# Layer-normed state-space scan with gating, projection and gated residual output

A Trainium2 kernel in raw Bass, and a series of changes to it. Each change is traced through the code, then its result is given.

The kernel processes four segments of 1024 tokens; each segment has four groups of eight heads, so 128 units of softplus, decay and scan run through double-buffered `z_ps`, `e_sb`, `d_sb`, `a_sb` and `b_sb` slots. TensorE fills PSUM, ScalarE does Exp and Ln, VectorE does clamps, scans, masks and products, GpSimd does squares and residual updates, and the sync engine moves tokens. Within a group, work for the next segment (`p_` helpers) and for the previous segment (`e_` helpers) is slotted between the units. Counting semaphores order the engines: each wait names the count that a producer's completions must have reached. After the loop a tail finishes the last segment's four steps in PSUM banks that the loop has released, listed in `y_last` and `m_last`.

## The inputs

The reference program's inputs, by name, type and shape:

~~~text
L0_attn_x: float32 [2, 2048, 256]
L0_attn_Wx: float32 [256, 288]
L0_attn_Wg: float32 [256, 256]
L0_attn_bg: float32 [256]
L0_attn_Wo: float32 [256, 256]
L0_attn_A: float32 [32, 128]
L0_attn_Dp: float32 [32]
L0_ffn_weight: float32 [256, 256]
L0_ffn_bias: float32 [256]
~~~

## The kernel

This version passes the check below. Parts that the changes do not touch are left out, as marked.

~~~python
from contextlib import ExitStack
import concourse.bass as bass
import numpy as np
from concourse import mybir
F32 = mybir.dt.float32
BF16 = mybir.dt.bfloat16
ALU = mybir.AluOpType
ACT = mybir.ActivationFunctionType
AX_X = mybir.AxisListType.X
P = 128
BLK = 32
STEP = 256
SP_CLAMP = 40.0
LN_EPS = 1e-5
W_EPS = 1e-10
C_ID, C_MASK, C_EYE, C_KEEP, C_KEEP1, C_REP = 0, 128, 160, 192, 194, 196
C_COLS = C_REP + 256
def shape_constants(heads, dm):
    t = np.zeros((P, C_COLS), np.float32)
    row = np.arange(P)
    t[:, C_ID:C_ID + P] = np.eye(P)
    t[:, C_MASK:C_MASK + BLK] = row[:, None] % BLK == np.arange(BLK)
    t[:, C_EYE:C_EYE + heads] = (row[:, None] % heads == np.arange(heads)) & (row[:, None] < 3 * heads)
    t[:, C_KEEP] = np.where(row >= heads, -1.0, 0.0)
    t[:, C_KEEP + 1] = np.where(row >= 2 * heads, -1.0, 0.0)
    t[:, C_KEEP1] = np.where(row >= 1, -1.0, 0.0)
    t[:, C_KEEP1 + 1] = np.where(row >= 2, -1.0, 0.0)
    t[:heads, C_REP:C_REP + dm] = np.arange(dm) // (dm // heads) == np.arange(heads)[:, None]
    return t
def program(nc, x, Wx, Wg, bg, Wo, A, Dp, Wf, bf, consts, out):
    batch, length, DM = x.shape
    H, N = A.shape
    assert N == P and DM == 2 * P and H == 32 and Wx.shape[1] == 2 * N + H
    TOK = batch * length
    SEG = 1024
    SEGS = TOK // SEG
    SEGS_PER_ROW = length // SEG
    assert SEGS == 4 and SEGS_PER_ROW == 2
    HG = 8
    GROUPS = H // HG
    STEPS = SEG // STEP
    assert STEPS == GROUPS == 4
    TT = STEP // P
    TILES = SEG // P
    PARTS = 4
    NSTEPS = SEGS * STEPS
    K3 = 3 * H
    with ExitStack() as ctx:
        def sb(name, shape, dt=F32):
            return ctx.enter_context(nc.sbuf_tensor(name, shape, dt))
        def ps(name, shape):
            return ctx.enter_context(nc.psum_tensor(name, shape, F32))
        def sem(name):
            return ctx.enter_context(nc.semaphore(name))
# ... lines 55 to 92 left out
        SLOTS = SEGS * GROUPS + 1
# ... lines 94 to 118 left out
        def quarters(buf):
            flat = buf[:, :, :].rearrange("p a n -> p (a n)")
            return [flat[:, 512 * T:512 * T + 512] for T in range(STEPS)]
        def ring(s, k, i, more=0):
            if isinstance(k, int):
                first = STEP * (4 * s + 2 * k + i + more) % (3 * SEG)
                return slice(first, first + STEP)
            return bass.ds(STEP * (4 * s + i + more + 2 * k), STEP)
        def p_front(s, g):
            return s + 1 < SEGS and not (s + 2 == SEGS and isinstance(g, int) and g == GROUPS - 1)
        def cols_of(k, i):
            return bass.ds(STEP * (2 * k + i), STEP)
        def pairs(eng, s, groups):
            if s < 2:
                with eng.Fori(0, 2) as k:
                    groups(k)
            else:
                for k in range(2):
                    groups(k)
        halves = "p (t d) -> p t d"
        x_first = (xp[:, 0], xp[:, 1], xe[:, 0], xe[:, 1])
        xn_first = [q.rearrange(halves, t=TT) for q in quarters(e_sb)]
        xt_first = (m0[:, :], y_ps[:, :], m0[:, :], y_ps[:, :])
        proj_first = (m12[:, :, :], z_ps[:, 1, :].rearrange("p (a n) -> p a n", a=2)) * 2
        y_last = (y_ps[:, :], z_ps[:, 0, 0:512], z_ps[:, 1, 0:512], z_ps[:, 1, 512:1024])
        m_last = (z_ps[:, 0, 512:1024], m12[:, 0, :], m12[:, 1, :], m0[:, :])
        ym_last, ys_last, yfull_last, prod_last = quarters(e_sb), quarters(d_sb), quarters(a_sb), quarters(b_sb)
        xe_tail = hs[:, 0, 0, :].rearrange("p (a t d) -> p a t d", a=2, t=TT)
        w_in = [sem(f"w_in{i}") for i in range(9)]
        setup_v, setup_p, setup_pe, setup_a = sem("setup_v"), sem("setup_p"), sem("setup_pe"), sem("setup_a")
        z_ready, exp_done, ln_done = sem("z_ready"), sem("exp_done"), sem("ln_done")
        d_ready, a_ready, b_ready, h_ready = sem("d_ready"), sem("a_ready"), sem("b_ready"), sem("h_ready")
        carry_done, y_ready, y_masked, y_done = sem("carry_done"), sem("y_ready"), sem("y_masked"), sem("y_done")
        c_cur_ready = sem("c_cur_ready")
        y_halved = sem("y_halved")
        rows_copied, rows_left = sem("rows_copied"), sem("rows_left")
        x_in = [sem(f"x_in{i}") for i in range(4)]
        stat_done, aggr_done, vpe_done, rstd_done = sem("stat_done"), sem("aggr_done"), sem("vpe_done"), sem("rstd_done")
        xn_done, xt_ready, xnt_done, proj_ready = sem("xn_done"), sem("xt_ready"), sem("xnt_done"), sem("proj_ready")
        hi_done, res_done, mid_done, split_done = sem("hi_done"), sem("res_done"), sem("mid_done"), sem("split_done")
        xe_in = [sem("xe_in0"), sem("xe_in1")]
# ... lines 160 to 174 left out
        def _(sp):
            def load_p(T, i, wait):
                if wait:
                    sp.wait_ge(xn_done, T - 1)
                sp.dma_start(xp[:, i, :, :], x_rows[:, bass.ds(TT * T, TT), :]).then_inc(x_in[i], 16)
            def load_e(T, i, pair, wait):
                if wait:
                    sp.wait_ge(stored[i], 16 * pair)
                sp.dma_start(xe[:, i, :, :], x_rows[:, bass.ds(TT * T, TT), :]).then_inc(xe_in[i], 16)
            def store_e(T, i):
                sp.wait_ge(out_done, T + 1)
                sp.dma_start(out_rows[:, bass.ds(TT * T, TT), :], xe[:, i, :, :]).then_inc(stored[i], 16)
# ... lines 187 to 205 left out
            with sp.Fori(4, 8) as kk:
                for i in range(2):
                    store_e(2 * kk + i - 4, i)
                    load_e(2 * kk + i - 2, i, kk - 1, True)
            sp.wait_ge(y_masked, PARTS * (NSTEPS - 1) + PARTS + 1)
            sp.dma_start(xe_tail, x_rows[:, TT * (NSTEPS - 2):TT * NSTEPS, :].rearrange("p (a t) d -> p a t d", a=2)
                         ).then_inc(xe_tail_in, 16)
            for T in (NSTEPS - 4, NSTEPS - 3):
                store_e(T, T % 2)
            for i in range(2):
                sp.wait_ge(out_done, NSTEPS - 2 + i + 1)
                sp.dma_start(out_rows[:, bass.ds(TT * (NSTEPS - 2 + i), TT), :], xe_tail[:, i]).then_inc(tail_stored, 16)
            for i in range(2):
                sp.wait_ge(stored[i], 16 * (NSTEPS // 2 - 1))
            sp.wait_ge(tail_stored, 2 * 16)
        @block.gpsimd
        def _(pool):
            def p_rstd(s, k, i, q=0):
                T = 4 * s + 2 * k + i
                pool.wait_ge(aggr_done, 2 * T + 2)
                nc.gpsimd.tensor_tensor(vpe[:, q, :], mv[:, q, :, 1], eps[:, :], ALU.add).then_inc(vpe_done, 1)
                pool.wait_ge(vpe_done, T + 1)
                nc.gpsimd.tensor_tensor(rstd[:, q, :], vpe[:, q, :], half[:, :], ALU.pow).then_inc(rstd_done, 1)
            def e_xs(s, k, i, used=True):
                if used:
                    pool.wait_ge(n_ready, 2 * (4 * s + 2 * k + i))
                nc.gpsimd.tensor_copy(xs[:, :, :], xnt[:, :, ring(s, k, i)]).then_inc(xs_ready, 1)
            def e_out(s, k, i, product=prod[:, :], res=None):
                T = 4 * s + 2 * k + i
                if res is None:
                    res = xe[:, i, :, :]
                    pool.wait_ge(xe_in[i], 16 * (2 * s + k) + 16)
                else:
                    pool.wait_ge(xe_tail_in, 16)
                pool.wait_ge(prod_done, T + 2)
                nc.gpsimd.tensor_tensor(res, res, product.rearrange("p (a d) -> p a d", a=TT), ALU.subtract
                                        ).then_inc(out_done, 1)
# ... lines 243 to 253 left out
            def last_states(G, g, i):
                pool.wait_ge(h_ready, HG * G + HG + 1)
                nc.gpsimd.tensor_copy(carry[:, bass.ds(HG * g, HG)], hs[:, i, :, SEG - 1]).then_inc(carry_done, 1)
            for s in range(SEGS):
                def groups(k):
                    for i in range(2):
                        g = 2 * k + i
                        G = 4 * s + g
                        has_e = s > 0
                        for j in range(HG):
                            U = HG * G + j
                            pool.wait_ge(d_ready, U + 3)
                            nc.gpsimd.tensor_tensor(b_sb[:, j % 2, :], d_sb[:, j % 2, :], d_sb[:, j % 2, :],
                                                    ALU.mult).then_inc(b_ready, 1)
# ... lines 268 to 291 left out
        def _(act):
            def p_xnt(s, k, i, xt=m0[:, :]):
                T = 4 * s + 2 * k + i
                act.wait_ge(xt_ready, T + 1)
                nc.scalar.activation(xnt[:, :, ring(s, k, i)],
                                     xt.rearrange("p (a t) -> p a t", a=2), ACT.Copy).then_inc(xnt_done, 1)
            def p_hi_d(s, k, i, proj=m12):
                act.wait_ge(proj_ready, 2 * (4 * s + 2 * k + i) + 1)
                nc.scalar.activation(hi_d[:, :], proj[0:K3, 0, 0:STEP], ACT.Copy)
            def p_hi(s, k, i, proj=m12):
                cols = cols_of(k, i)
                act.wait_ge(proj_ready, 2 * (4 * s + 2 * k + i) + 2)
                nc.scalar.activation(bsp[:, s % 2, 0, cols], proj[:, 1, 0:STEP], ACT.Copy)
                nc.scalar.activation(c_seg[:, s % 2, cols], proj[:, 1, STEP:2 * STEP], ACT.Copy).then_inc(hi_done, 1)
            def p_mid(s, k, i):
                T = 4 * s + 2 * k + i
                act.wait_ge(res_done, T + 2)
                nc.scalar.activation(bsp[:, s % 2, 1, cols_of(k, i)], res_b[:, :], ACT.Copy)
                nc.scalar.activation(mid_d[:, :], res_d[:, :], ACT.Copy).then_inc(mid_done, 1)
            def e_ln(s, k, i, q):
                n = 2 * (4 * s + 2 * k + i) + q + 1
                act.wait_ge(n_ready, n)
                nc.scalar.activation(sg[:, q, :], m12[:, q, :], ACT.Exp).then_inc(nexp_done, 1)
                act.wait_ge(nexp_done, n)
                nc.scalar.activation(sg[:, q, :], sg[:, q, :], ACT.Ln, bias=1.0).then_inc(nln_done, 1)
            def e_sg(s, k, i, q):
                act.wait_ge(sp_done, 2 * (4 * s + 2 * k + i) + q + 1)
                nc.scalar.activation(sg[:, q, :], sg[:, q, :], ACT.Exp, scale=-1.0).then_inc(sg_done, 1)
            def l_ln(T, q):
                act.wait_ge(l_n_ready, 2 * T + q + 1)
                if q:
                    act.wait_ge(yfull_done, 4 * (SEGS - 2) + T + 1)
                nc.scalar.activation(sg[:, q, :], m12[:, q, :], ACT.Exp).then_inc(l_nexp_done, 1)
                act.wait_ge(l_nexp_done, 2 * T + q + 1)
                nc.scalar.activation(sg[:, q, :], sg[:, q, :], ACT.Ln, bias=1.0).then_inc(l_nln_done, 1)
            def l_sg(T):
                act.wait_ge(l_sp_done, 2 * T + 1)
                nc.scalar.activation(sg[:, 0, :], sg[:, 0, :], ACT.Exp, scale=-1.0).then_inc(l_sg_done, 1)
            nc.scalar.preload_act_table_set("natural_log_exp_and_others")
# ... lines 331 to 337 left out
            act.wait_ge(w_in[0], 16)
            nc.scalar.activation(ident_bf[:, :], ident, ACT.Copy).then_inc(setup_a, 1)
            act.wait_ge(w_in[3], 16)
            nc.scalar.activation(prod[:, :], xs_w.rearrange("p a b -> p (a b)"), ACT.Abs).then_inc(setup_a, 1)
            def selectors(c):
                heads = slice(H // 2 * c, H // 2 * c + H // 2)
                nc.scalar.activation(sel[:, heads, :], cst[:, C_EYE + H // 2 * c:C_EYE + H // 2 * c + H // 2, None]
                                     .to_broadcast([P, H // 2, P]), ACT.Copy)
# ... lines 346 to 349 left out
            for T in range(STEPS):
# ... lines 351 to 355 left out
                if T == 0:
                    act.wait_ge(setup_pe, 1)
                    nc.scalar.activation(a_t[:, :], z_ps[:, 0, 0:H], ACT.Copy).then_inc(setup_a, 1)
                    nc.scalar.activation(dp[:, :], z_ps[:, 0, H:H + 2], ACT.Copy).then_inc(setup_a, 1)
                if T == 1:
                    act.wait_ge(w_in[6], 16)
# ... lines 362 to 372 left out
            nc.scalar.activation(wgn[:, :, :], wgn[:, :, :], ACT.Copy, scale=-1.0).then_inc(setup_a, 1)
            def unit_a(G, g, j):
                act.wait_ge(d_ready, HG * G + j + 3)
                nc.scalar.activation(a_sb[:, j % 2, :], d_sb[:, j % 2, :], ACT.Exp,
                                     scale=a_t[:, bass.ds(HG * g + j, 1)]).then_inc(a_ready, 1)
            for s in range(SEGS):
                def groups(k):
                    for i in range(2):
                        g = 2 * k + i
                        G = 4 * s + g
                        has_p, has_e = s + 1 < SEGS, s > 0
                        for j in range(HG):
                            U = HG * G + j
                            act.wait_ge(z_ready, U + 1)
                            nc.scalar.activation(e_sb[:, j % 2, :], z_ps[:, j % 2, :], ACT.Exp).then_inc(exp_done, 1)
                            act.wait_ge(exp_done, U + 1)
                            nc.scalar.activation(e_sb[:, j % 2, :], e_sb[:, j % 2, :], ACT.Ln, bias=1.0).then_inc(ln_done, 1)
                            if j > 0:
                                unit_a(G, g, j - 1)
                            elif i > 0:
                                unit_a(G - 1, g - 1, HG - 1)
                            if j == 0 and has_e:
                                e_ln(s - 1, k, i, 0)
                            if j == 1 and has_e:
                                e_sg(s - 1, k, i, 0)
                                e_ln(s - 1, k, i, 1)
                            if j == 2 and has_p:
                                p_xnt(s + 1, k, i)
                            if j == 2 and has_e:
                                e_sg(s - 1, k, i, 1)
                            if j == 4 and has_p:
                                p_hi_d(s + 1, k, i)
                                p_hi(s + 1, k, i)
                            if j == 4 and not has_p:
                                l_ln(g, 0)
                            if j == 5 and has_p:
                                p_mid(s + 1, k, i)
                            if j == 5 and not has_p:
                                l_sg(g)
                            if j == 6 and not has_p:
                                l_ln(g, 1)
                    unit_a(G, g, HG - 1)
                pairs(act, s, groups)
            for T in range(STEPS):
                act.wait_ge(l_sp_done, 2 * T + 2)
                nc.scalar.activation(gate_l[T], gate_l[T], ACT.Exp, scale=-1.0).then_inc(l_gate_done, 1)
        @block.vector
        def _(dve):
            vs = [0]
            def own(ins):
                vs[0] += 1
                ins.then_inc(setup_v, 1)
                dve.wait_ge(setup_v, vs[0])
            def p_stats(s, k, i, src=None, q=0):
                T = 4 * s + 2 * k + i
# ... lines 428 to 436 left out
                for t in range(TT):
                    nc.vector.bn_aggr(mv[:, q, t, :], stat[:, q, t, :]).then_inc(aggr_done, 1)
            def p_norm(s, k, i, src=None, dst=xn, q=0):
                src = xp[:, i % 2] if src is None else src
                dve.wait_ge(rstd_done, 4 * s + 2 * k + i + 1)
                for t in range(TT):
                    ins = nc.vector.tensor_scalar(dst[:, t, :], src[:, t, :], mv[:, q, t, 0:1], rstd[:, q, t:t + 1],
                                                  ALU.subtract, ALU.mult)
                ins.then_inc(xn_done, 1)
            def p_res(s, k, i, proj=m12):
                dve.wait_ge(hi_done, 4 * s + 2 * k + i + 1)
                nc.vector.tensor_tensor(res_b[:, :], proj[:, 1, 0:STEP],
                                        bsp[:, s % 2, 0, cols_of(k, i)], ALU.subtract)
                nc.vector.scalar_tensor_tensor(res_d[:, :], hi_d[:, :], cst[0:K3, C_KEEP:C_KEEP + 1],
                                               proj[0:K3, 0, 0:STEP], ALU.mult, ALU.add).then_inc(res_done, 1)
            def p_low(s, k, i):
                cols = cols_of(k, i)
                dve.wait_ge(mid_done, 4 * s + 2 * k + i + 1)
                nc.vector.tensor_tensor(bsp[:, s % 2, 2, cols], res_b[:, :], bsp[:, s % 2, 1, cols], ALU.subtract)
                nc.vector.scalar_tensor_tensor(dsp[:, s % 2, cols], mid_d[:, :], cst[0:K3, C_KEEP + 1:C_KEEP + 2],
                                               res_d[:, :], ALU.mult, ALU.add).then_inc(split_done, 1)
            def e_sp(s, k, i, q):
                dve.wait_ge(nln_done, 2 * (4 * s + 2 * k + i) + q + 1)
                nc.vector.scalar_tensor_tensor(sg[:, q, :], sg[:, q, :], SP_CLAMP, m12[:, q, :], ALU.min, ALU.max
                                               ).then_inc(sp_done, 1)
            def e_silu(s, k, i):
                dve.wait_ge(sg_done, 2 * (4 * s + 2 * k + i) + 1)
                nc.vector.tensor_tensor(tt_f[:, :], m12[:, 0, :], sg[:, 0, :], ALU.mult).then_inc(silu_done, 1)
            def l_sp(T, q):
                dst = gate_l[T] if q else sg[:, 0, :]
                dve.wait_ge(l_nln_done, 2 * T + q + 1)
                nc.vector.scalar_tensor_tensor(dst, sg[:, q, :], SP_CLAMP, m12[:, q, :], ALU.min, ALU.max).then_inc(l_sp_done, 1)
            def l_silu(T):
                dve.wait_ge(l_sg_done, T + 1)
                nc.vector.tensor_tensor(silu_l[T], m12[:, 0, :], sg[:, 0, :], ALU.mult).then_inc(l_silu_done, 1)
            def e_ys(s, k, i, dst=ys[:, :, :, :]):
                if s == SEGS - 1:
                    dve.wait_ge(y_done, PARTS * SEGS * GROUPS + 2 * k + i + 2)
                nc.vector.tensor_copy(dst, y_tok[:, bass.ds(TT * (2 * k + i), TT), HG + H * s:HG + H * s + H, None]
                                      .to_broadcast([P, TT, H, DM // H])).then_inc(ys_ready, 1)
            def e_yfull(s, k, i, m=m0[:, :], gate=None, dst=yfull[:, :, :]):
                T = 4 * s + 2 * k + i
                dve.wait_ge(mix_ready, T + 1)
                if gate is None:
                    gate = sg[:, 1, :]
                    dve.wait_ge(sg_done, 2 * T + 2)
                else:
                    dve.wait_ge(l_gate_done, T % STEPS + 1)
                nc.vector.tensor_tensor(dst, m.rearrange("p (a t) -> p a t", a=2), gate.rearrange("p (a t) -> p a t", a=2),
                                        ALU.mult).then_inc(yfull_done, 1)
            def e_prod(s, k, i, m=m0[:, :], silu=None, dst=prod[:, :]):
                T = 4 * s + 2 * k + i
                dve.wait_ge(s_ready, T + 1)
                if silu is None:
                    silu = tt_f[:, :]
                    dve.wait_ge(silu_done, T + 1)
                nc.vector.tensor_tensor(dst, m, silu, ALU.mult).then_inc(prod_done, 1)
            def y_mask(G, p, bank=y_ps[:, :], dst=ym[:, :]):
                dve.wait_ge(y_ready, PARTS * G + p + 1)
                dve.wait_ge(y_done, PARTS * G + p + 1)
                nc.vector.tensor_tensor(dst.rearrange("p (a l) -> p a l", l=BLK),
                                        bank.rearrange("p (a l) -> p a l", l=BLK),
                                        mask[:, None, :].to_broadcast([P, 512 // BLK, BLK]), ALU.mult).then_inc(y_masked, 1)
            def y_sum(G, p, src=None):
                if src is None:
                    src = yh[:, :, :].rearrange("p (t h) l -> p t h l", t=2)
                    dve.wait_ge(y_halved, PARTS * G + p + 1)
                else:
                    src = src.rearrange("p (t h l) -> p t h l", t=2, l=BLK)
                    dve.wait_ge(y_masked, PARTS * G + p + 2)
                nc.vector.tensor_reduce(y_tok[:, 2 * p:2 * p + 2, bass.ds(HG * G, HG)], src, AX_X, ALU.add
                                        ).then_inc(y_done, 1)
            def unit_d(G, j):
                dve.wait_ge(ln_done, HG * G + j + 1)
                nc.vector.scalar_tensor_tensor(d_sb[:, j % 2, :], e_sb[:, j % 2, :], SP_CLAMP, z_ps[:, j % 2, :],
                                               ALU.min, ALU.max).then_inc(d_ready, 1)
            def unit_scan(s, G, g, j, i):
                U = HG * G + j
                dve.wait_ge(a_ready, U + 1)
                dve.wait_ge(b_ready, U + 1)
                start = carry[:, bass.ds(HG * g + j, 1)] if s % 2 else 0.0
                nc.vector.tensor_tensor_scan(hs[:, i, j, :], a_sb[:, j % 2, :], b_sb[:, j % 2, :], start,
                                             ALU.mult, ALU.add).then_inc(h_ready, 1)
            def stats0(T):
                p_stats(0, T // 2, T % 2, x_first[T], T)
            def norm0(T):
                p_norm(0, T // 2, T % 2, x_first[T], xn_first[T], T)
            def res0(T):
                if T > 0:
                    dve.wait_ge(split_done, T)
                p_res(0, T // 2, T % 2, proj_first[T])
            def low0(T):
                p_low(0, T // 2, T % 2)
# ... lines 530 to 568 left out
            marks["wf"] = vs[0]
            def rows_rest(part, dst):
                dve.wait_ge(rows_copied, part + 1)
                keep = cst[0:3, C_KEEP1 + part:C_KEEP1 + part + 1]
                nc.vector.scalar_tensor_tensor(dst[:, :, :], rows_hi[:, :, :], keep, rows[:, :, :], ALU.mult, ALU.add
                                               ).then_inc(rows_left, 1)
# ... lines 575 to 583 left out
            for s in range(SEGS):
                if s % 2:
                    dve.wait_ge(carry_done, 4 * (s // 2) + 4)
                def groups(k):
                    for i in range(2):
                        g = 2 * k + i
                        G = 4 * s + g
                        has_p, has_e = s + 1 < SEGS, s > 0
                        for j in range(HG):
                            unit_d(G, j)
                            if j % 2 == 1:
                                y_mask(G, j // 2)
                            if j == 3 and has_e:
                                e_ys(s - 1, k, i)
                            if j == 5 and has_e:
                                e_yfull(s - 1, k, i)
                            if j == 7 and has_e:
                                e_prod(s - 1, k, i)
                            if j > 0:
                                unit_scan(s, G, g, j - 1, i)
                            elif i > 0:
                                unit_scan(s, G - 1, g - 1, HG - 1, i - 1)
                            if j > 0 and j % 2 == 0:
                                y_sum(G, j // 2 - 1)
                            if j == 0 and i > 0:
                                y_sum(G - 1, PARTS - 1)
                            if j == 0 and has_e:
                                e_sp(s - 1, k, i, 0)
                            if j == 1 and has_e:
                                e_silu(s - 1, k, i)
                                e_sp(s - 1, k, i, 1)
                            if j == 4 and has_p:
                                p_res(s + 1, k, i)
                            if j == 4 and p_front(s, g):
                                p_stats(s + 1, k, i + 1)
                            if j == 4 and not has_p:
                                l_sp(g, 0)
                            if j == 5 and has_p:
                                p_low(s + 1, k, i)
                            if j == 5 and not has_p:
                                l_silu(g)
                            if j == 6 and not has_p:
                                l_sp(g, 1)
                            if j == 6 and p_front(s, g):
                                p_norm(s + 1, k, i + 1)
                    unit_scan(s, G, g, HG - 1, 1)
                    y_sum(G, PARTS - 1)
                pairs(dve, s, groups)
            for T in range(STEPS + 2):
                if T < STEPS:
                    y_mask(SEGS * GROUPS, T, y_last[T], ym_last[T])
                    y_sum(SEGS * GROUPS, T, ym_last[T])
                    e_ys(SEGS - 1, T // 2, T % 2, ys_last[T].rearrange("p (t h e) -> p t h e", t=TT, h=H))
                if 1 <= T <= STEPS:
                    e_yfull(SEGS - 1, (T - 1) // 2, (T - 1) % 2, m_last[T - 1], gate_l[T - 1],
                            yfull_last[T - 1].rearrange("p (a n) -> p a n", a=2))
                if T >= 2:
                    e_prod(SEGS - 1, (T - 2) // 2, T % 2, m_last[T - 2], silu_l[T - 2],
                           prod_last[T - 2])
        @block.tensor
        def _(pe):
            def unit_z(s, G, g, j):
                pe.wait_ge(d_ready, HG * G + j + 1)
                if j == 0:
                    pe.wait_ge(split_done, 4 * s + 4)
                for r in range(3):
                    for c in range(2):
                        nc.tensor.matmul(z_ps[:, j % 2, 512 * c:512 * c + 512], ident_bf[:, :],
                                         bsp[:, s % 2, r, 512 * c:512 * c + 512], start=(r == 0), stop=False)
                for c in range(2):
                    ins = nc.tensor.matmul(z_ps[:, j % 2, 512 * c:512 * c + 512], sel[0:K3, HG * g + j, :],
                                           dsp[:, s % 2, 512 * c:512 * c + 512], start=False, stop=True)
                ins.then_inc(z_ready, 1)
            def y_part(G, i, p, bank=y_ps):
                Y = PARTS * G + p
                if p == 0:
                    pe.wait_ge(h_ready, HG * G + 1)
                pe.wait_ge(y_masked, Y + 1)
                for q in range(2):
                    for c in range(4):
                        t0 = 256 * p + P * q + BLK * c
                        ins = nc.tensor.matmul(bank[BLK * c:BLK * c + BLK, 256 * q:256 * q + 256],
                                               c_cur[:, t0:t0 + BLK], hs[:, 1 - i, :, t0:t0 + BLK], start=True, stop=True)
                ins.then_inc(y_ready, 1)
            def p_xt(s, k, i, e_before, src=xn, dst=m0):
                T = 4 * s + 2 * k + i
                pe.wait_ge(xn_done, T + 1)
                if e_before is not None:
                    pe.wait_ge(prod_done, e_before + 1)
                for c in range(2):
                    for t in range(TT):
                        ins = nc.tensor.transpose(dst[:, STEP * c + P * t:STEP * c + P * t + P],
                                                  src[:, t, P * c:P * c + P], ident)
                ins.then_inc(xt_ready, 1)
            def p_db(s, k, i, e_now, proj=m12, p_free=None):
                T = 4 * s + 2 * k + i
                cols = ring(s, k, i)
                pe.wait_ge(xnt_done, T + 1)
                pe.wait_ge(res_done, T + 1 if p_free is None else p_free)
                if e_now is not None:
                    pe.wait_ge(silu_done, e_now)
                for c in range(2):
                    ins = nc.tensor.matmul(proj[0:K3, 0, 0:STEP], wdb[:, c, :, :].rearrange("p r h -> p (r h)"),
                                           xnt[:, c, cols], start=(c == 0), stop=(c == 1))
                ins.then_inc(proj_ready, 1)
            def p_bc(s, k, i, e_now, proj=m12):
                cols = ring(s, k, i)
                if e_now is not None:
                    pe.wait_ge(sp_done, 2 * e_now)
                for o in range(2):
                    for c in range(2):
                        ins = nc.tensor.matmul(proj[:, 1, STEP * o:STEP * o + STEP], wx[:, c, P * o:P * o + P],
                                               xnt[:, c, cols], start=(c == 0), stop=(c == 1))
                ins.then_inc(proj_ready, 1)
            def ffn(src, ready):
                for t in range(TT):
                    dst = m12[:, 0, DM * t:DM * t + DM]
                    for c in range(2):
                        nc.tensor.matmul(dst, src[:, c, P * t:P * t + P], wfn[:, c, :], start=(c == 0), stop=False)
                    ins = nc.tensor.matmul(dst, ones_bf[:, 0:P], rows_bf[:, 1, :], start=False, stop=True)
                ins.then_inc(ready, 1)
            def gate(s, k, i, o, ready):
                dst = m12[:, 1, STEP * o:STEP * o + STEP]
                for c in range(2):
                    nc.tensor.matmul(dst, wgn[:, c, P * o:P * o + P], xnt[:, c, ring(s, k, i)],
                                     start=(c == 0), stop=False)
                ins = nc.tensor.matmul(dst, rows_bf[:, 0, P * o:P * o + P], ones_bf[:, :], start=False, stop=True)
                if o == 1:
                    ins.then_inc(ready, 1)
            def e_mix(s, k, i, ys_src=ys, m=m0):
                pe.wait_ge(ys_ready, 4 * s + 2 * k + i + 1)
                for c in range(2):
                    dst = m[:, STEP * c:STEP * c + STEP]
                    nc.tensor.matmul(dst, dp_diag[:, c, :], xnt[:, c, ring(s, k, i)], start=True, stop=False)
                    for t in range(TT):
                        ins = nc.tensor.matmul(dst[:, P * t:P * t + P],
                                               ys_src[:, t, H // 2 * c:H // 2 * c + H // 2, :].rearrange("p h e -> p (h e)"),
                                               ident, start=False, stop=(t == TT - 1))
                ins.then_inc(mix_ready, 1)
            def e_s(s, k, i, src=yfull, m=m0):
                pe.wait_ge(yfull_done, 4 * s + 2 * k + i + 1)
                for t in range(TT):
                    for c in range(2):
                        ins = nc.tensor.matmul(m[:, DM * t:DM * t + DM], src[:, c, P * t:P * t + P], wo[:, c, :],
                                               start=(c == 0), stop=(c == 1))
                ins.then_inc(s_ready, 1)
            def xt0(T):
                if T >= 2:
                    pe.wait_ge(xnt_done, T - 1)
                p_xt(0, T // 2, T % 2, None, xn_first[T], xt_first[T])
            def proj0(T):
                p_db(0, T // 2, T % 2, None, proj_first[T], T if T >= 2 else 1)
                p_bc(0, T // 2, T % 2, None, proj_first[T])
            pe.wait_ge(w_in[0], 16)
# ... lines 738 to 745 left out
            for c in range(2):
                ins = nc.tensor.matmul(z_ps[:, 0, H + c:H + c + 1], cst[0:H, C_REP + P * c:C_REP + P * c + P],
                                       dp_in[:, :], start=True, stop=True)
            ins.then_inc(setup_pe, 1)
            xt0(2)
            proj0(1)
            pe.wait_ge(setup_v, marks["wsum"])
            nc.tensor.matmul(z_ps[:, 0, 512:513], ones[:, :], wstat[:, 0:1], start=True, stop=True).then_inc(setup_pe, 1)
            xt0(3)
            proj0(2)
            proj0(3)
            pe.wait_ge(setup_v, marks["wf"])
            for c in range(2):
                for o in range(2):
                    ins = nc.tensor.transpose(m0[:, DM * c + P * o:DM * c + P * o + P],
                                              tt_f[:, DM * o + P * c:DM * o + P * c + P], ident)
            ins.then_inc(setup_pe, 1)
            pe.wait_ge(setup_a, 4)
            for s in range(SEGS):
                def groups(k):
                    for i in range(2):
                        g = 2 * k + i
                        G = 4 * s + g
# ... lines 769 to 771 left out
                        for j in range(HG):
                            unit_z(s, G, g, j)
                            if j == 0 and has_e:
                                if has_p:
                                    pe.wait_ge(res_done, p_now + 1)
                                else:
                                    pe.wait_ge(res_done, NSTEPS + 1)
                                    if g > 0:
                                        pe.wait_ge(l_silu_done, g)
                                if s == 1 or (s == 2 and g == 0):
                                    pe.wait_ge(xs_ready, e_now + 1)
# ... lines 783 to 789 left out
                            if j == 1 and has_e:
                                if not has_p and g > 0:
                                    pe.wait_ge(l_sp_done, 2 * g)
                                for o in range(2):
                                    gate(s - 1, k, i, o, n_ready)
# ... lines 795 to 804 left out
                            if j == 5 and has_e:
                                if has_p:
                                    pe.wait_ge(xnt_done, p_now + 1)
                                pe.wait_ge(prod_done, e_now + 1)
                                e_mix(s - 1, k, i)
                            if j == 6 and not has_p:
                                pe.wait_ge(sp_done, 2 * e_now + 2)
                                for o in range(2):
                                    gate(s, k, i, o, l_n_ready)
                            if j == 7 and has_e:
                                e_s(s - 1, k, i)
                if s == 1:
                    pe.wait_ge(rows_left, 2)
                    pe.wait_ge(setup_a, 7)
                    pe.wait_ge(setup_p, 2)
                    pe.wait_ge(w_in[5], 16)
                pairs(pe, s, groups)
            def last(T, what, *args):
                what(SEGS - 1, T // 2, T % 2, *args, m_last[T])
            for T in range(STEPS + 2):
                if T < STEPS:
                    y_part(SEGS * GROUPS, 0, T, y_last[T])
                if 1 <= T <= STEPS:
                    if T == 4:
                        pe.wait_ge(prod_done, NSTEPS - STEPS + 1)
                    if T == 2:
                        pe.wait_ge(l_silu_done, STEPS)
                    last(T - 1, e_mix, ys_last[T - 1].rearrange("p (t h e) -> p t h e", t=TT, h=H))
                if T >= 2:
                    last(T - 2, e_s, yfull_last[T - 2].rearrange("p (a n) -> p a n", a=2))
_INS = ["L0_attn_x", "L0_attn_Wx", "L0_attn_Wg", "L0_attn_bg", "L0_attn_Wo", "L0_attn_A", "L0_attn_Dp",
        "L0_ffn_weight", "L0_ffn_bias"]
def kernel(**inputs):
    import concourse.bacc as _bacc
    from concourse.bass_utils import run_bass_kernel_spmd as _run
    nc = _bacc.Bacc("TRN2", target_bir_lowering=False, num_devices=1)
    arrays, args = {}, []
    for name in _INS:
        a = np.ascontiguousarray(inputs[name])
        arrays[name] = a
        args.append(nc.dram_tensor(name, a.shape, mybir.dt.from_np(a.dtype), kind="ExternalInput").ap())
    heads, dm = arrays["L0_attn_A"].shape[0], arrays["L0_attn_x"].shape[2]
    arrays["shape_constants"] = shape_constants(heads, dm)
    args.append(nc.dram_tensor("shape_constants", (P, C_COLS), F32, kind="ExternalInput").ap())
    args.append(nc.dram_tensor("out", arrays["L0_attn_x"].shape, F32, kind="ExternalOutput").ap())
    program(nc, *args)
    r = _run(nc, [arrays], core_ids=[0])
    return r.results[0]["out"]
~~~

## The check

Each version is built for the chip and then run in the instruction-level simulator with its race detector on. The run must end, and the outputs must be finite and agree with the reference within bounds. A version can fail by a data race (a PSUM bank conflict among them), a semaphore race, a deadlock, NaN or inf, wrong values, a read of memory that it has not written, or a refusal by the build. The simulator fills memory that was never written with NaN and refuses most reads of bytes that still belong to an earlier tile.

## Change 1, to the kernel above

~~~diff
--- before.py
+++ after.py
@@ -141,7 +141,7 @@
         xt_first = (m0[:, :], y_ps[:, :], m0[:, :], y_ps[:, :])
         proj_first = (m12[:, :, :], z_ps[:, 1, :].rearrange("p (a n) -> p a n", a=2)) * 2
         y_last = (y_ps[:, :], z_ps[:, 0, 0:512], z_ps[:, 1, 0:512], z_ps[:, 1, 512:1024])
-        m_last = (z_ps[:, 0, 512:1024], m12[:, 0, :], m12[:, 1, :], m0[:, :])
+        m_last = (m12[:, 0, :], z_ps[:, 0, 512:1024], m12[:, 1, :], m0[:, :])
         ym_last, ys_last, yfull_last, prod_last = quarters(e_sb), quarters(d_sb), quarters(a_sb), quarters(b_sb)
         xe_tail = hs[:, 0, 0, :].rearrange("p (a t d) -> p a t d", a=2, t=TT)
         w_in = [sem(f"w_in{i}") for i in range(9)]
@@ -385,6 +385,8 @@
                             U = HG * G + j
                             act.wait_ge(z_ready, U + 1)
                             nc.scalar.activation(e_sb[:, j % 2, :], z_ps[:, j % 2, :], ACT.Exp).then_inc(exp_done, 1)
+                            if j == 3 and has_e:
+                                e_sg(s - 1, k, i, 1)
                             act.wait_ge(exp_done, U + 1)
                             nc.scalar.activation(e_sb[:, j % 2, :], e_sb[:, j % 2, :], ACT.Ln, bias=1.0).then_inc(ln_done, 1)
                             if j > 0:
@@ -398,8 +400,6 @@
                                 e_ln(s - 1, k, i, 1)
                             if j == 2 and has_p:
                                 p_xnt(s + 1, k, i)
-                            if j == 2 and has_e:
-                                e_sg(s - 1, k, i, 1)
                             if j == 4 and has_p:
                                 p_hi_d(s + 1, k, i)
                                 p_hi(s + 1, k, i)
@@ -597,7 +597,7 @@
                                 e_ys(s - 1, k, i)
                             if j == 5 and has_e:
                                 e_yfull(s - 1, k, i)
-                            if j == 7 and has_e:
+                            if j == 7 and has_e and not (s == SEGS - 1 and g == GROUPS - 1):
                                 e_prod(s - 1, k, i)
                             if j > 0:
                                 unit_scan(s, G, g, j - 1, i)
@@ -627,6 +627,8 @@
                             if j == 6 and p_front(s, g):
                                 p_norm(s + 1, k, i + 1)
                     unit_scan(s, G, g, HG - 1, 1)
+                    if s == SEGS - 1 and g == GROUPS - 1:
+                        e_prod(s - 1, k, i)
                     y_sum(G, PARTS - 1)
                 pairs(dve, s, groups)
             for T in range(STEPS + 2):
@@ -710,16 +712,20 @@
                 ins = nc.tensor.matmul(dst, rows_bf[:, 0, P * o:P * o + P], ones_bf[:, :], start=False, stop=True)
                 if o == 1:
                     ins.then_inc(ready, 1)
-            def e_mix(s, k, i, ys_src=ys, m=m0):
-                pe.wait_ge(ys_ready, 4 * s + 2 * k + i + 1)
+            def e_mix(s, k, i, ys_src=ys, m=m0, x_part=True, y_part=True):
+                if y_part:
+                    pe.wait_ge(ys_ready, 4 * s + 2 * k + i + 1)
                 for c in range(2):
                     dst = m[:, STEP * c:STEP * c + STEP]
-                    nc.tensor.matmul(dst, dp_diag[:, c, :], xnt[:, c, ring(s, k, i)], start=True, stop=False)
-                    for t in range(TT):
+                    if x_part:
+                        nc.tensor.matmul(dst, dp_diag[:, c, :], xnt[:, c, ring(s, k, i)],
+                                         start=(y_part or c == 0), stop=False)
+                    for t in range(TT if y_part else 0):
                         ins = nc.tensor.matmul(dst[:, P * t:P * t + P],
                                                ys_src[:, t, H // 2 * c:H // 2 * c + H // 2, :].rearrange("p h e -> p (h e)"),
-                                               ident, start=False, stop=(t == TT - 1))
-                ins.then_inc(mix_ready, 1)
+                                               ident, start=False, stop=(t == TT - 1 and (x_part or c == 1)))
+                if y_part:
+                    ins.then_inc(mix_ready, 1)
             def e_s(s, k, i, src=yfull, m=m0):
                 pe.wait_ge(yfull_done, 4 * s + 2 * k + i + 1)
                 for t in range(TT):
@@ -819,19 +825,35 @@
                     pe.wait_ge(setup_p, 2)
                     pe.wait_ge(w_in[5], 16)
                 pairs(pe, s, groups)
-            def last(T, what, *args):
-                what(SEGS - 1, T // 2, T % 2, *args, m_last[T])
-            for T in range(STEPS + 2):
-                if T < STEPS:
-                    y_part(SEGS * GROUPS, 0, T, y_last[T])
-                if 1 <= T <= STEPS:
-                    if T == 4:
-                        pe.wait_ge(prod_done, NSTEPS - STEPS + 1)
-                    if T == 2:
-                        pe.wait_ge(l_silu_done, STEPS)
-                    last(T - 1, e_mix, ys_last[T - 1].rearrange("p (t h e) -> p t h e", t=TT, h=H))
-                if T >= 2:
-                    last(T - 2, e_s, yfull_last[T - 2].rearrange("p (a n) -> p a n", a=2))
+            def last_x(T):
+                e_mix(SEGS - 1, T // 2, T % 2, None, m_last[T], y_part=False)
+            def last_y(T):
+                y_part(SEGS * GROUPS, 0, T, y_last[T])
+            def last_mix(T):
+                e_mix(SEGS - 1, T // 2, T % 2, ys_last[T].rearrange("p (t h e) -> p t h e", t=TT, h=H), m_last[T],
+                      x_part=False)
+            def last_s(T):
+                e_s(SEGS - 1, T // 2, T % 2, yfull_last[T].rearrange("p (a n) -> p a n", a=2), m_last[T])
+            pe.wait_ge(l_silu_done, STEPS)
+            last_x(0)
+            pe.wait_ge(d_ready, SEGS * GROUPS * HG + 1)
+            last_x(1)
+            pe.wait_ge(l_sp_done, 2 * STEPS)
+            last_x(2)
+            last_y(0)
+            last_y(1)
+            last_mix(0)
+            last_y(2)
+            pe.wait_ge(prod_done, NSTEPS - STEPS + 1)
+            last_x(3)
+            last_mix(1)
+            last_s(0)
+            last_y(3)
+            last_mix(2)
+            last_s(1)
+            last_mix(3)
+            last_s(2)
+            last_s(3)
 _INS = ["L0_attn_x", "L0_attn_Wx", "L0_attn_Wg", "L0_attn_bg", "L0_attn_Wo", "L0_attn_A", "L0_attn_Dp",
         "L0_ffn_weight", "L0_ffn_bias"]
 def kernel(**inputs):
~~~

The change swaps the first two `m_last` buffers, moves `e_sg(s - 1, k, i, 1)` into step 3, defers the last group's `e_prod`, and splits the final `e_mix` into early `last_x` and later `last_mix`. Two things are to be checked: whether each `last_x` waits until its `m_last` bank's last reader has finished, and whether `last_mix` accumulates onto what `last_x` left there.

`l_silu(3)` raises the fourth `l_silu_done` and reads `m12[:, 0, :]` last; PE waits for `STEPS` = 4 before `last_x(0)`. `unit_a` waits `HG * G + j + 3` for its own `unit_d`, so `d_ready` 129 before `last_x(1)` means unit 126, the last user of `z_ps` slot 0; ScalarE's Exp precedes it through `exp_done` and `ln_done`. The eighth `l_sp_done` is `l_sp(3, 1)`, last reader of `m12[:, 1, :]`. `e_out` waits `T + 2`, so `prod_done` 13 is `e_prod` for T = 11, the loop's last read of `m0`. Every bank is free when written. The deferred `e_prod` still runs once, before the tail, and `e_sg` in step 3 waits for an `sp_done` that VectorE raises in step 1.

In `last_x`, `start=(y_part or c == 0)` is true only for c = 0. The Trainium skill's PSUM page says the first-matmul flag clears the written bits of the whole 2 KiB bank, and an unflagged matmul overwrites where the bit is clear and adds where it is set. So columns 0–255, then 256–511, are stored and marked. Calls between `last_x(T)` and `last_mix(T)` use other banks; `last_y(1)` takes `z_ps[:, 0, 0:512]`. The `ident` matmuls, all `start=False`, therefore add.

Verdict: it passes the check.

Result: the version passed the check.

## Change 2, to the kernel above

This one passes the check and is taken as given; a later change starts from it.

~~~diff
--- before.py
+++ after.py
@@ -141,7 +141,7 @@
         xt_first = (m0[:, :], y_ps[:, :], m0[:, :], y_ps[:, :])
         proj_first = (m12[:, :, :], z_ps[:, 1, :].rearrange("p (a n) -> p a n", a=2)) * 2
         y_last = (y_ps[:, :], z_ps[:, 0, 0:512], z_ps[:, 1, 0:512], z_ps[:, 1, 512:1024])
-        m_last = (z_ps[:, 0, 512:1024], m12[:, 0, :], m12[:, 1, :], m0[:, :])
+        m_last = (m12[:, 0, :], z_ps[:, 0, 512:1024], m12[:, 1, :], m0[:, :])
         ym_last, ys_last, yfull_last, prod_last = quarters(e_sb), quarters(d_sb), quarters(a_sb), quarters(b_sb)
         xe_tail = hs[:, 0, 0, :].rearrange("p (a t d) -> p a t d", a=2, t=TT)
         w_in = [sem(f"w_in{i}") for i in range(9)]
@@ -597,7 +597,7 @@
                                 e_ys(s - 1, k, i)
                             if j == 5 and has_e:
                                 e_yfull(s - 1, k, i)
-                            if j == 7 and has_e:
+                            if j == 7 and has_e and not (s == SEGS - 1 and g == GROUPS - 1):
                                 e_prod(s - 1, k, i)
                             if j > 0:
                                 unit_scan(s, G, g, j - 1, i)
@@ -627,6 +627,8 @@
                             if j == 6 and p_front(s, g):
                                 p_norm(s + 1, k, i + 1)
                     unit_scan(s, G, g, HG - 1, 1)
+                    if s == SEGS - 1 and g == GROUPS - 1:
+                        e_prod(s - 1, k, i)
                     y_sum(G, PARTS - 1)
                 pairs(dve, s, groups)
             for T in range(STEPS + 2):
@@ -710,16 +712,20 @@
                 ins = nc.tensor.matmul(dst, rows_bf[:, 0, P * o:P * o + P], ones_bf[:, :], start=False, stop=True)
                 if o == 1:
                     ins.then_inc(ready, 1)
-            def e_mix(s, k, i, ys_src=ys, m=m0):
-                pe.wait_ge(ys_ready, 4 * s + 2 * k + i + 1)
+            def e_mix(s, k, i, ys_src=ys, m=m0, x_part=True, y_part=True):
+                if y_part:
+                    pe.wait_ge(ys_ready, 4 * s + 2 * k + i + 1)
                 for c in range(2):
                     dst = m[:, STEP * c:STEP * c + STEP]
-                    nc.tensor.matmul(dst, dp_diag[:, c, :], xnt[:, c, ring(s, k, i)], start=True, stop=False)
-                    for t in range(TT):
+                    if x_part:
+                        nc.tensor.matmul(dst, dp_diag[:, c, :], xnt[:, c, ring(s, k, i)],
+                                         start=(y_part or c == 0), stop=False)
+                    for t in range(TT if y_part else 0):
                         ins = nc.tensor.matmul(dst[:, P * t:P * t + P],
                                                ys_src[:, t, H // 2 * c:H // 2 * c + H // 2, :].rearrange("p h e -> p (h e)"),
-                                               ident, start=False, stop=(t == TT - 1))
-                ins.then_inc(mix_ready, 1)
+                                               ident, start=False, stop=(t == TT - 1 and (x_part or c == 1)))
+                if y_part:
+                    ins.then_inc(mix_ready, 1)
             def e_s(s, k, i, src=yfull, m=m0):
                 pe.wait_ge(yfull_done, 4 * s + 2 * k + i + 1)
                 for t in range(TT):
~~~

## Change 3, on top of change 2

~~~diff
--- before.py
+++ after.py
@@ -141,7 +141,7 @@
         xt_first = (m0[:, :], y_ps[:, :], m0[:, :], y_ps[:, :])
         proj_first = (m12[:, :, :], z_ps[:, 1, :].rearrange("p (a n) -> p a n", a=2)) * 2
         y_last = (y_ps[:, :], z_ps[:, 0, 0:512], z_ps[:, 1, 0:512], z_ps[:, 1, 512:1024])
-        m_last = (m12[:, 0, :], z_ps[:, 0, 512:1024], m12[:, 1, :], m0[:, :])
+        m_last = (z_ps[:, 0, 512:1024], m12[:, 0, :], m12[:, 1, :], m0[:, :])
         ym_last, ys_last, yfull_last, prod_last = quarters(e_sb), quarters(d_sb), quarters(a_sb), quarters(b_sb)
         xe_tail = hs[:, 0, 0, :].rearrange("p (a t d) -> p a t d", a=2, t=TT)
         w_in = [sem(f"w_in{i}") for i in range(9)]
@@ -597,7 +597,7 @@
                                 e_ys(s - 1, k, i)
                             if j == 5 and has_e:
                                 e_yfull(s - 1, k, i)
-                            if j == 7 and has_e and not (s == SEGS - 1 and g == GROUPS - 1):
+                            if j == 7 and has_e:
                                 e_prod(s - 1, k, i)
                             if j > 0:
                                 unit_scan(s, G, g, j - 1, i)
@@ -627,8 +627,6 @@
                             if j == 6 and p_front(s, g):
                                 p_norm(s + 1, k, i + 1)
                     unit_scan(s, G, g, HG - 1, 1)
-                    if s == SEGS - 1 and g == GROUPS - 1:
-                        e_prod(s - 1, k, i)
                     y_sum(G, PARTS - 1)
                 pairs(dve, s, groups)
             for T in range(STEPS + 2):
~~~

The change restores the earlier `m_last` order and the last group's `e_prod` at step 7, while `e_mix` keeps its `x_part` and `y_part` options. Two things are to be checked: whether `e_mix` with default options issues the same matmuls, flags and `mix_ready` increment as the original, and whether the tail's waits leave `z_ps[:, 0, 512:1024]` and `m12[:, 0, :]` free before `e_mix` writes them.

With `x_part` and `y_part` both true, `e_mix` waits for `ys_ready`, and `start=(y_part or c == 0)` is true for both c, as `start=True` was. `range(TT if y_part else 0)` is `range(TT)`, and `stop=(t == TT - 1 and (x_part or c == 1))` reduces to `t == TT - 1`. One `mix_ready` increment follows. The tail passes `ys_src` and `m` by position and leaves the options alone, so the matmuls, flags and count are those of the original helper.

At T = 0 the tail's `y_part` waits for `h_ready` 129. `last_states` expects `HG * G + HG + 1` for a complete group, so 129 is all 128 scans. The scan of unit 126 waited for `a_ready` 127, and its `unit_a` for `d_ready` 129, the `unit_d` that last read `z_ps` slot 0; ScalarE's Exp finished before that through `exp_done` and `ln_done`. So `z_ps[:, 0, 512:1024]` is free at T = 1. At T = 2 `pe.wait_ge(l_silu_done, STEPS)` demands `l_silu(3)`, the last reader of `m12[:, 0, :]`, before that bank is written.

Verdict: it passes the check.

Result: the version passed the check.

## Change 4, on top of change 1

~~~diff
--- before.py
+++ after.py
@@ -385,8 +385,6 @@
                             U = HG * G + j
                             act.wait_ge(z_ready, U + 1)
                             nc.scalar.activation(e_sb[:, j % 2, :], z_ps[:, j % 2, :], ACT.Exp).then_inc(exp_done, 1)
-                            if j == 3 and has_e:
-                                e_sg(s - 1, k, i, 1)
                             act.wait_ge(exp_done, U + 1)
                             nc.scalar.activation(e_sb[:, j % 2, :], e_sb[:, j % 2, :], ACT.Ln, bias=1.0).then_inc(ln_done, 1)
                             if j > 0:
@@ -400,6 +398,8 @@
                                 e_ln(s - 1, k, i, 1)
                             if j == 2 and has_p:
                                 p_xnt(s + 1, k, i)
+                            if j == 2 and has_e:
+                                e_sg(s - 1, k, i, 1)
                             if j == 4 and has_p:
                                 p_hi_d(s + 1, k, i)
                                 p_hi(s + 1, k, i)
~~~

The change moves `e_sg(s - 1, k, i, 1)` from between step 3's Exp and Ln to the end of step 2 in the ScalarE loop. Two things are to be checked: whether `sp_done` for `q = 1` can arrive without VectorE needing a later ScalarE instruction, and whether `sg[:, 1, :]` is transformed and `sg_done` raised exactly once per step before `e_yfull`.

`e_sg(s - 1, k, i, 1)` waits for `sp_done` 2T + 2, raised by `e_sp(s - 1, k, i, 1)` in VectorE step 1. Up to that call VectorE needs these from ScalarE: `ln_done` 8G + 2 for `unit_d`, `a_ready` 8G + 1 for the scan of step 0, `sg_done` 2T + 1 for `e_silu`, and `nln_done` 2T + 2 for `e_sp`. Their producers are the Ln of step 1, `unit_a(G, g, j - 1)` at j = 1, `e_sg(s - 1, k, i, 0)` and `e_ln(s - 1, k, i, 1)`. All four stand in ScalarE's step 1, ahead of the wait at the end of step 2, so the wait holds up nothing it depends on.

The ScalarE loop now has one call for q = 0, at step 1, and one for q = 1, at step 2. They bring `sg_done` to 2T + 1 and 2T + 2. `e_yfull` in VectorE step 5 waits for 2T + 2, so it reads `sg[:, 1, :]` after exactly one negated exponential. In the last segment `l_ln(g, 1)` overwrites that half only after `yfull_done` counts this read.

Verdict: it passes the check.

Result: the version passed the check.

## Change 5, on top of change 1

~~~diff
--- before.py
+++ after.py
@@ -141,7 +141,7 @@
         xt_first = (m0[:, :], y_ps[:, :], m0[:, :], y_ps[:, :])
         proj_first = (m12[:, :, :], z_ps[:, 1, :].rearrange("p (a n) -> p a n", a=2)) * 2
         y_last = (y_ps[:, :], z_ps[:, 0, 0:512], z_ps[:, 1, 0:512], z_ps[:, 1, 512:1024])
-        m_last = (m12[:, 0, :], z_ps[:, 0, 512:1024], m12[:, 1, :], m0[:, :])
+        m_last = (z_ps[:, 0, 512:1024], m12[:, 0, :], m12[:, 1, :], m0[:, :])
         ym_last, ys_last, yfull_last, prod_last = quarters(e_sb), quarters(d_sb), quarters(a_sb), quarters(b_sb)
         xe_tail = hs[:, 0, 0, :].rearrange("p (a t d) -> p a t d", a=2, t=TT)
         w_in = [sem(f"w_in{i}") for i in range(9)]
~~~

The change swaps the first two entries of `m_last`, so the tail's step 0 uses `z_ps[:, 0, 512:1024]` and step 1 uses `m12[:, 0, :]`. Two things are to be checked: whether the `l_silu_done` wait before `last_x(0)` covers the last reads of `z_ps[:, 0, 512:1024]` by ScalarE and `unit_d`, and whether `m12[:, 0, :]` is free when `last_x(1)` writes it.

`last_x(0)` now writes `z_ps[:, 0, 512:1024]` behind `pe.wait_ge(l_silu_done, STEPS)`. The fourth `l_silu_done` is `l_silu(3)`, the final VectorE call in step 5 of the last group; it waits on ScalarE's `l_sg`, also in step 5. Unit 126 is step 6, slot `j % 2` = 0: ScalarE's Exp of that step and VectorE's `unit_d(G, 6)` both read `z_ps[:, 0, :]`, and both stand after step 5 on their queues. PE's `unit_z` for unit 127 waits for `d_ready` 128, which is unit 125, and `e_s` in step 7 waits for `yfull_done` from step 5. The wait that names unit 126, `d_ready` 129, stands after the write. So the first `dp_diag` matmul can write the bank while `unit_d` reads it. The Trainium skill's PSUM page makes two engines in one bank and quadrant a collision, and z of head 30 is overwritten besides.

`last_x(1)` writes `m12[:, 0, :]` after `l_silu_done` 4, and `l_silu(3)` is its last reader, so that place holds.

Verdict: it fails with a data race.

Result: the version failed with a data race.

~~~text
PsumBankConflict: PSUM bank conflict (core 0): PE WRITE(z_ps) and the earlier DVE READ(z_ps) both use PSUM bank 1, partitions 0-31, and nothing orders them: the earlier instruction is DVE instruction #653 and engine PE is only synchronized with DVE instructions through #652. Two engines may not access one 2048-byte PSUM bank within the same 32-partition quadrant at the same time, reads included and whether or not their bytes overlap (here partitions 0-127 on DVE and 0-127 on PE): the bank is one single-ported RAM per partition and the hardware does not arbitrate. On trn2 the NEFF runs to completion and NRT reports TRAINIUM_NC_ERROR_TYPE_PSUM_COLLISION (NRT_EXEC_COMPLETED_WITH_ERR, code 1004), a colliding read can return corrupted data and a colliding Activation or DVE write is mostly dropped; measured for every pairing of a PE write, an Activation read or write and a DVE read or write in one block, clean across quadrants and across banks. Order the two with a semaphore wait, or put them on different banks. (neuron-cc's scheduler fences such pairs, in a pass concourse does not run; Tile serializes the accesses to each PSUM bank.)
[cut]
~~~
